# A change to a kernel

A Trainium2 kernel in raw Bass. Each change is traced through the code before it is run; then its result is given, and at the end why.

## The inputs

The reference program's inputs, by name, type and shape:

~~~text
x: float32 [6250, 256]
src: int32 [100000]
dst: int32 [100000]
edge_attr_16: float32 [100000, 16]
edge_attr_4: float32 [100000, 4]
L0_gnn_W_n: float32 [256, 256]
L0_gnn_attn_l: float32 [8, 32, 4]
L0_gnn_attn_r: float32 [8, 32, 4]
L0_gnn_attn_m: float32 [8, 16, 4]
L1_gnn_pW0: float32 [256, 256]
L1_gnn_pb0: float32 [256]
L1_gnn_lW0: float32 [256, 256]
L1_gnn_lb0: float32 [256]
L1_gnn_rW0: float32 [256, 256]
L1_gnn_pW1: float32 [256, 256]
L1_gnn_pb1: float32 [256]
L1_gnn_lW1: float32 [256, 256]
L1_gnn_lb1: float32 [256]
L1_gnn_rW1: float32 [256, 256]
L1_gnn_pW2: float32 [256, 256]
L1_gnn_pb2: float32 [256]
L1_gnn_lW2: float32 [256, 256]
L1_gnn_lb2: float32 [256]
L1_gnn_rW2: float32 [256, 256]
L1_gnn_ln_w: float32 [256]
L1_gnn_ln_b: float32 [256]
~~~

## The kernel

This version passes the check below. Parts that the changes do not touch are left out, as marked.

~~~python
import numpy as np
import concourse.bass as bass
from concourse import mybir
from contextlib import ExitStack
from itertools import count
fp32 = mybir.dt.float32
int32 = mybir.dt.int32
ALU = mybir.AluOpType
ACT = mybir.ActivationFunctionType
AX = mybir.AxisListType
P = 128
N, E, D = 6250, 100000, 256
HEADS, HD, KINDS, FEATS = 8, 32, 4, 16
LAYERS = 3
BLOCKS = -(-N // P)
TILES = 7
# ... lines 17 to 28 stand in the diff
DELAY = 2
STARTS = [SUPER * q // GROUP for q in range(GROUP)]
GROUPS = BLOCKS // GROUP
assert BLOCKS == GROUP * GROUPS and CHUNKS == SUPER * SUPERS and SUPERS == GROUPS
HW = HD + 1
WIDE = HEADS * HW
DENSE = 1536
HALF = 512
PASSES = DENSE // HALF
DENSE_BLOCKS = DENSE // P
PASS_BLOCKS = HALF // P
PITCH = N * P // E
WIDTH = 6
MARGIN = (P - WIDTH * PITCH) // 2
LAST_TILE = -(-E // P)
FIRST_TILE = (DENSE - MARGIN) // PITCH
WORK = -(-(LAST_TILE - FIRST_TILE) // WIDTH)
OWN = FIRST_TILE + -(-(DENSE - PITCH * FIRST_TILE + MARGIN) // (WIDTH * PITCH)) * WIDTH
TURNED = 3 * P
PLACES = CHUNKS * TILES
PLACE_OFF = -FIRST_TILE % WIDTH
PLACE_GROUPS = -(-(PLACES + PLACE_OFF) // WIDTH)
assert PITCH * E == N * P and PITCH * FIRST_TILE + MARGIN <= DENSE
RUN = 48
# ... lines 53 to 57 left out
LINE = CHUNKS * TILES
REAL = E - (P - 1) * LINE
REACH = P + 2 * RUN
SPAN = OWN + 2 * RUN
# ... lines 62 to 69 stand in the diff
LN_EPS = 1e-5
NORM_EPS = 1e-12
SLOPE = 0.2
ROOT_SEED = float(0x5f3759df)
# ... lines 74 to 79 left out
        self.sem, self.buffers = sem, buffers
    def done(self, n):
        return self.buffers + n + 1
    def free(self, n):
        return n + 1
def phase(nc, name, **sems):
    stack = ExitStack()
    made = Mem()
    made.of = {}
    name = f"{name}{next(PHASE_NUMBERS)}"
    for key, buffers in sems.items():
        sem = nc.alloc_semaphore(f"{name}_{key}")
        made.of[key] = sem if buffers is None else Count(sem, buffers)
        if buffers:
            nc.gpsimd.sem_inc(sem, buffers)
    handles = [c.sem if isinstance(c, Count) else c for c in made.of.values()]
    def clear():
        nc.clear_and_free_semaphores(handles)
        nc.all_engine_barrier()
    stack.callback(clear)
    nc.all_engine_barrier()
    return stack, stack.enter_context(nc.Block()), made.of
# ... lines 102 to 106 left out
def setup(nc, m, a):
    stack, block, s = phase(nc, "setup", zeroed=0, iota=0, loaded=None, tr_w=0, wt_done=0, fold=0, done_v=0, dv=0, conv=0,
# ... lines 109 to 111 left out
    with stack:
# ... lines 113 to 124 left out
        def _(sp):
# ... lines 126 to 141 left out
            sp.dma_start(m.right_dram[BLOCKS * P:TABLE], m.zeros).then_inc(s["zstored"], 16)
            sp.wait_ge(s["flag_far"].sem, 1)
            sp.dma_start(m.flag_dram[RUN:RUN + CHUNKS * CHUNK].rearrange("(p n) -> p n", p=P), m.lin_f).then_inc(s["fstored"], 16)
# ... lines 145 to 154 left out
            sp.dma_start(m.keys_dram[RUN + P * P:RUN + P * OWN].rearrange("(t e) -> t e", e=P),
                         m.key_rest[0:OWN - P]).then_inc(s["key_put"], 16)
            sp.dma_start(m.keys_dram[0:RUN].rearrange("(o e) -> o e", o=1), m.no_key[0:1]).then_inc(s["key_put"], 16)
            sp.dma_start(m.keys_dram[RUN + P * OWN:].rearrange("(o e) -> o e", o=1), m.no_key[0:1]).then_inc(s["key_put"], 16)
# ... lines 159 to 181 left out
        loads = 16 * (1 + TILES + 5 * LAYERS + 2 + 10 + 2 * HEADS)
        @block.vector
        def _(dve):
# ... lines 185 to 189 left out
            nc.vector.memset(m.zeros, 0.0).then_inc(s["zrows"].sem, 1)
# ... lines 191 to 194 left out
            nc.vector.tensor_scalar(m.ident[:], m.step[:], 0.0, None, ALU.is_equal).then_inc(s["dv"].sem, 1)
            dve.wait_ge(s["loaded"], loads)
# ... lines 197 to 233 left out
            nc.vector.tensor_copy(m.w_node[:, :, D:D + 2 * HEADS * KINDS],
                                  m.ps[:, 2:4, 0:2 * HEADS * KINDS]).then_inc(s["done_v"].sem, 1)
# ... lines 236 to 243 left out
        def _(pe):
            pe.wait_ge(s["odd"].sem, 3)
            nc.tensor.matmul(m.ps[0:1, 4, 0:1], m.odd[:], m.ones[:], start=True, stop=True).then_inc(s["odd_sum"].sem, 1)
            pe.wait_ge(s["loaded"], loads)
# ... lines 248 to 285 left out
def node_features(nc, m, a):
    stack, block, s = phase(nc, "nodes", x0=None, x1=None, ln_stats=0, ln_mv=0, ln_sqrt=0, ln_rstd=0, ln_shift=0, h=2, trans=2, ht=1,
                            mm=GROUP, evac=4, stored=None, out_free=1, zero=0)
    x_g, table, right = group_rows(a["x"]), group_rows(m.table0), group_rows(m.right_dram[0:BLOCKS * P])
    with stack:
# ... lines 291 to 297 left out
        def _(pool):
            with pool.Fori(0, GROUPS) as g:
                pool.wait_ge(s["evac"].sem, s["evac"].done((g + 1) * GROUP - 1))
                group_dma(pool, table, g, m.table_rows, store=True).then_inc(s["stored"], 16)
                group_dma(pool, right, g, m.right_rows, store=True).then_inc(s["stored"], 16)
# ... lines 303 to 333 left out
        def _(act):
            def norm(g, b, turn):
                act.wait_ge(s["ln_mv"].sem, s["ln_mv"].done(g))
                nc.scalar.activation(m.std[:, b, :], m.mv[:, b, :, 1], ACT.Sqrt, bias=m.eps_ln[:, 0:1]).then_inc(s["ln_sqrt"].sem, 1)
                act.wait_ge(s["ln_shift"].sem, s["ln_shift"].done(g))
                act.wait_ge(s["trans"].sem, s["trans"].free(g))
                for j in range(GROUP):
                    last = nc.scalar.activation(m.h[:, b, j, :], m.x_in[:, b, j, :], ACT.Relu,
                                                bias=m.shift[:, b, j:j + 1], scale=m.rstd[:, b, j:j + 1])
# ... lines 343 to 364 left out
        at = c * TILES + t
# ... lines 366 to 372 left out
def count_piece(nc, dve, m, s, piece):
# ... lines 374 to 377 left out
    counted, before = s["counted"].sem, 5 * r - 2 if r else 0
    if kind == 0:
# ... lines 380 to 383 left out
        nc.vector.tensor_tensor(m.same.rearrange("p (s i) -> p s i", s=RUN_PART),
                                m.keys[:, None, 0:SWEEP].to_broadcast([P, RUN_PART, SWEEP]),
                                moved(m.keys[:], RUN_PART * r + 1, [[1, RUN_PART], [1, SWEEP]]), ALU.is_equal).then_inc(counted, 1)
# ... lines 387 to 396 left out
def place_cells(nc, dve, m, s):
# ... lines 398 to 400 left out
    nc.vector.scalar_tensor_tensor(m.later, m.later, NOWHERE, m.keys[:, RUN:RUN + OWN], ALU.mult, ALU.add).then_inc(counted, 1)
# ... lines 402 to 424 left out
        last = nc.tensor.transpose(m.ps[:, bank, k * P:(k + 1) * P], rows[:, k * P:(k + 1) * P], m.ident[:])
# ... lines 426 to 430 left out
def project_relu(nc, act, m, s, n):
    act.wait_ge(s["evac"].sem, s["evac"].done(n))
    nc.scalar.activation(m.b_msg[:], m.b_msg[:], ACT.Relu).then_inc(s["relu"].sem, 1)
# ... lines 434 to 441 left out
        last = nc.tensor.matmul(m.ps[:, 5, :], m.b_hT[:, k * P:(k + 1) * P], m.w_pr[:, l, k, :], start=(k == 0), stop=(k == 1))
    last.then_inc(s["proj"].sem, 1)
def project_bias(nc, dve, m, s, l, n):
# ... lines 445 to 447 left out
    nc.vector.tensor_tensor(of_block(m.root, n), m.ps[:, 5, D:2 * D], m.bias[:, l, D:2 * D], ALU.add).then_inc(s["evac"].sem, 1)
# ... lines 449 to 463 left out
def norm_sqrt(nc, act, m, s, n):
    act.wait_ge(s["mv"].sem, s["mv"].done(n))
    nc.scalar.activation(m.b_std[:], m.b_mv[:, 1:2], ACT.Sqrt, bias=m.eps_ln[:, 0:1]).then_inc(s["std"].sem, 1)
def norm_apply(nc, act, m, s, rows, func, n):
    act.wait_ge(s["shift"].sem, s["shift"].done(n))
    act.wait_ge(s["h_free"].sem, s["h_free"].free(n))
    nc.scalar.activation(m.b_h[:], rows, func, bias=m.b_shift[:, 0:1], scale=m.b_rstd[:, 0:1]).then_inc(s["h"].sem, 1)
# ... lines 471 to 473 left out
def inverse_sqrt(nc, dve, m, s, n):
    newton, at = s["newton"].sem, newton_steps(n)
    y, half, cube = m.b_inv_norm[:], m.b_half[:], m.b_cube[:]
    nc.vector.tensor_scalar(half, m.b_norm2[:], -0.5, None, ALU.mult)
    nc.vector.tensor_scalar(y.bitcast(int32), m.b_norm2[:].bitcast(int32), 1, None, ALU.logical_shift_right).then_inc(newton, 1)
    dve.wait_ge(newton, at[0])
    nc.vector.tensor_scalar(y.bitcast(int32), y.bitcast(int32), -1.0, ROOT_SEED, ALU.mult, ALU.add).then_inc(newton, 1)
# ... lines 481 to 484 left out
        last = nc.vector.scalar_tensor_tensor(y, cube, 1.5, y, ALU.add, ALU.mult)
        last.then_inc(newton if i + 2 < NEWTON else s["inv_norm"].sem, 1)
class AttentionNodes:
# ... lines 488 to 518 left out
    def vector(nc, dve, m, s):
# ... lines 520 to 522 left out
        def second(n):
# ... lines 524 to 537 left out
            nc.vector.tensor_tensor(m.b_o[:].rearrange("p (h c) -> p h c", c=HD), heads[:, :, 0:HD],
                                    m.b_weight[:, :, None].to_broadcast([P, HEADS, HD]), ALU.mult).then_inc(s["norm"].sem, 1)
# ... lines 540 to 557 left out
class LayerNodes:
# ... lines 559 to 589 left out
                pe.wait_ge(s["at"].sem, s["at"].free(n))
# ... lines 591 to 593 left out
                pe.wait_ge(s["at"].sem, s["at"].done(n))
# ... lines 595 to 631 left out
    def scalar(self, nc, act, m, s):
# ... lines 633 to 640 left out
                nc.scalar.activation(m.b_aT[:], m.ps[:, 0, 0:D], ACT.Copy).then_inc(s["at"].sem, 1)
        def second(n):
            if there(n):
                act.wait_ge(s["o"].sem, s["o"].done(n))
                nc.scalar.activation(m.b_ey[:], m.b_o[:], ACT.Square, accum_out=m.b_norm2[:, 0:1]).then_inc(s["norm2"].sem, 1)
                if not self.final:
                    act.wait_ge(s["inv_norm"].sem, s["inv_norm"].done(n))
                    act.wait_ge(s["htrans"].sem, s["htrans"].free(n))
                    nc.scalar.activation(m.b_h[:], m.b_o[:], ACT.Silu, scale=m.b_inv_norm[:, 0:1]).then_inc(s["h"].sem, 1)
# ... lines 650 to 653 left out
def nodes_alone(nc, m, a, name, nodes):
    stack, block, s = phase(nc, name, **nodes.sems)
# ... lines 656 to 681 left out
    for part in range(PASSES):
# ... lines 683 to 713 left out
def chunk_tiles(q):
    at = FIRST_TILE + q * WIDTH
    return range(at, min(at + WIDTH, LAST_TILE))
def landed(u):
    return 16 * sum(len(chunk_tiles(v % WORK)) for v in range(u % RING, u + 1, RING))
def window_base(q):
    return PITCH * FIRST_TILE - MARGIN + q * WIDTH * PITCH
def ring_pieces(at, cols):
    pieces = []
    while cols > 0:
        some = min(cols, TURNED - at % TURNED)
        pieces.append((at % TURNED, some))
# ... lines 726 to 732 stand in the diff
                            lmm=1, o=1, norm2=0, floor=0, newton=0, inv_norm=0, h=1,
                            htrans=1, ht=1, proj=1, evac=1, relu=0, put0=None, put1=None,
                            stats=0, mv=0, square=0, length=0, shift=0, kept0=None, kept1=None, biased=0, scaled=0, out=1,
# ... lines 736 to 745 left out
    with stack:
        @block.gpsimd
        def _(pool):
            for w in sweeps:
                table_done(pool, w.l)
                for q in range(WORK):
                    u = w.chunk0 + q
                    k = u % RING
                    if u >= RING:
                        pool.wait_ge(s["summed"].sem, s["summed"].done(u - RING))
                    for j, t in enumerate(chunk_tiles(q)):
                        pool.indirect_dma_start(m.wide_ring[:, k, j, :], None, m.tables[w.l],
                                                bass.IndirectOffsetOnAxis(ap=m.src[:, t:t + 1], axis=0)).then_inc(s[f"rows{k}"], 16)
        @block.sync
        def _(sp):
            def stream(w, d):
# ... lines 762 to 764 left out
                sp.dma_start(m.a_rows[:, k, :], m.adj[j * P:(j + 1) * P, half * HALF:(half + 1) * HALF]).then_inc(s[f"stream{k}"], 16)
# ... lines 766 to 804 left out
        def _(pe):
            def sweep_step(w, d):
                u = w.step0 + d
                k, j = u % STREAM, d % BLOCKS
                pe.wait_ge(s[f"stream{k}"], 32 * (u // STREAM + 1))
                if j == 0:
                    pe.wait_ge(s["turned"].sem, s["turned"].free(w.pass0 + d // BLOCKS))
# ... lines 812 to 832 left out
            def combine(w, i, q=None):
# ... lines 834 to 836 left out
                if w.dense(i):
                    pe.wait_ge(s["turned"].sem, s["turned"].done(w.pass0 + n // PASS_BLOCKS))
# ... lines 839 to 861 left out
            for w in sweeps:
# ... lines 863 to 866 left out
                def chunk(q):
# ... lines 868 to 879 left out
                    pe.wait_ge(s[f"rows{u % RING}"], landed(u))
# ... lines 881 to 898 left out
        def _(dve):
            def compare(w, q):
                u, tiles = w.chunk0 + q, chunk_tiles(q)
                dve.wait_ge(s["summed"].sem, s["summed"].free(u))
                nc.vector.tensor_tensor(m.wide_hot[:, u % 2, 0:len(tiles), :], m.iota_ps[:, None, :].to_broadcast([P, len(tiles), P]),
                                        m.dst_at[:, tiles[0]:tiles[-1] + 1][:, :, None].to_broadcast([P, len(tiles), P]),
                                        ALU.is_equal).then_inc(s["onehot"].sem, 1)
# ... lines 906 to 988 left out
        def _(act):
            def keep(w, q):
                u = w.chunk0 + q
                act.wait_ge(s["summed"].sem, s["summed"].done(u))
                act.wait_ge(s["flipped"].sem, s["flipped"].free(u))
                nc.scalar.activation(m.kept_sums[:, u % 2, :], m.ps[:, 6 + u % 2, 0:D], ACT.Copy).then_inc(s["kept"].sem, 1)
            def first(w, i):
# ... lines 996 to 1002 left out
                if w.there(i - 2):
                    u = w.slot0 + i - 2
                    act.wait_ge(s["evac"].sem, s["evac"].done(u))
                    nc.scalar.activation(m.l_msg[:, u % 2, :], m.l_msg[:, u % 2, :], ACT.Relu).then_inc(s["relu"].sem, 1)
            def second(w, i):
# ... lines 1008 to 1010 left out
                if not w.final:
# ... lines 1012 to 1015 left out
                    nc.scalar.activation(m.b_h[:], m.b_o[:], ACT.Silu, scale=m.b_inv_norm[:, 0:1]).then_inc(s["h"].sem, 1)
# ... lines 1017 to 1023 left out
                nc.scalar.activation(m.l_msg[:, i % 2, :], m.b_o[:], ACT.Identity, bias=m.b_shift[:, 0:1],
                                     scale=m.b_inv_norm[:, 0:1]).then_inc(s["h"].sem, 1)
            def turn(w, part):
# ... lines 1027 to 1032 left out
                last.then_inc(s["turned"].sem, 1)
            for w in sweeps:
                turns = 0
                def chunk(q):
# ... lines 1037 to 1040 left out
                    keep(w, q)
                    if i is not None:
                        second(w, i)
                    if turns < PASSES and steps_done(q) >= (turns + 1) * BLOCKS:
                        turn(w, turns)
# ... lines 1046 to 1054 stand in the diff
                            keys=None, zeros=0, zeroed=None, counted=0, built=None)
# ... lines 1056 to 1062 stand in the diff
        slot_at[SUPER * g + STARTS[q] + 2] = n
    slot_at[CHUNKS], slot_at[CHUNKS + 1] = BLOCKS - 2, BLOCKS - 1
    assert len(slot_at) == BLOCKS and max(slot_at) == CHUNKS + 1
    steps = CHUNKS + 6
    def at_step(c, later):
        n = slot_at.get(c - later)
        return [] if n is None else [n]
# ... lines 1070 to 1072 left out
    def edges_in(eng, c):
        eng.wait_ge(s[f"edges{c % EDGES}"], 16 * loads * (c // EDGES + 1))
    def rows_in(eng, c):
        eng.wait_ge(s[f"rows{c % RING}"], 16 * TILES * (c // RING + 1))
    def score_at(c):
        return HEADS + c % SLOTS * TILES * HEADS
    with stack:
        @block.gpsimd
        def _(pool):
            placed = 0
            for c in range(CHUNKS):
# ... lines 1084 to 1094 stand in the diff
            pool.wait_ge(s["built"], 16 * OWN)
        @block.sync
        def _(sp):
# ... lines 1098 to 1115 stand in the diff
                    stored(sp, c)
                sp.wait_ge(s["kept"].sem, s["kept"].done(c))
                sp.dma_start(m.sums[bass.ds(at, P)], m.sums_out[:, c % 2, :]).then_inc(s[f"store{c % 2}"], 16)
            def sums_in(n):
# ... lines 1120 to 1125 left out
                sp.wait_ge(s["x1"].sem, s["x1"].done(n))
                sp.dma_start(block_rows(m.x1, n), m.b_o[:]).then_inc(s["x1_put"], 16)
            def message_out(n):
                sp.wait_ge(s["relu"].sem, s["relu"].done(n))
# ... lines 1130 to 1135 stand in the diff
                for n in range(BLOCKS):
# ... lines 1137 to 1143 stand in the diff
                        sp.wait_ge(s["zeros"].sem, 1)
                    sp.dma_start(block_rows(m.adj, c - ZERO_FROM).rearrange("p (k n) -> p k n", n=ZEROS),
                                 m.zero_rows[:, None, :].to_broadcast([P, DENSE // ZEROS, ZEROS])).then_inc(s["zeroed"], 16)
                if 0 < c <= CHUNKS:
                    window_out(c - 1)
                for n in at_step(c, 0):
                    x1_out(n)
                for n in at_step(c, 4):
# ... lines 1152 to 1158 left out
        def _(pe):
            def kinds_of(c):
                k = c % EDGES
                edges_in(pe, c)
                if c:
                    pe.wait_ge(s["masked"].sem, s["masked"].done(c - 1))
                nc.tensor.matmul(m.ps[:, 0, 0:TILES * 32], m.e_featT[:, k, :], m.attn_edge[:].rearrange("f t c -> f (t c)"),
                                 start=True, stop=False)
                pe.wait_ge(s["oht"].sem, s["oht"].done(c))
                for t in range(TILES):
                    last = nc.tensor.matmul(m.ps[:, 0, t * 32:(t + 1) * 32], m.one_hotT[:, t * P:(t + 1) * P],
                                            m.right[:, k, :], start=False, stop=False)
                last.then_inc(s["right"].sem, 1)
            def left_of(c):
                rows_in(pe, c)
                nc.tensor.matmul(m.ps[:, 0, 0:TILES * 32].rearrange("p (t n) -> p t n", t=TILES), m.ident[:],
                                 m.ring[:, c % RING, :, WIDE:ROW], start=False, stop=True).then_inc(s["kinds"].sem, 1)
            def to_heads(c):
                if c + 1 < CHUNKS:
                    pe.wait_ge(s["leaky"].sem, s["leaky"].done(c + 1))
                at, cols = score_at(c), TILES * HEADS
                nc.tensor.matmul(m.ps[0:cols, 1, 0:RUN], m.score[:, at - HEADS:at - HEADS + cols], m.ident[:, P - RUN:P],
                                 start=True, stop=True)
                nc.tensor.matmul(m.ps[0:cols, 1, RUN:RUN + P], m.score[:, at:at + cols], m.ident[:], start=True, stop=True)
                nc.tensor.matmul(m.ps[0:cols, 1, RUN + P:REACH], m.score[:, at + HEADS:at + HEADS + cols], m.ident[:, 0:RUN],
                                 start=True, stop=True).then_inc(s["xt"].sem, 1)
            def to_edges(c):
                cols = TILES * HEADS
                pe.wait_ge(s["bwd"].sem, s["bwd"].done(c))
                nc.tensor.transpose(m.ps[:, 1, 512 - cols:512], m.seg_max, m.ident[0:cols, 0:cols]).then_inc(s["mt"].sem, 1)
            def sum_tiles(c, tiles):
                parity, k = c % 2, c % RING
                if tiles[0] == 0:
                    pe.wait_ge(s["denoms"].sem, s["denoms"].done(c))
                    pe.wait_ge(s["weighed"].sem, s["weighed"].done(c))
                    pe.wait_ge(s["onehot"].sem, s["onehot"].done(c))
                    pe.wait_ge(s["kept"].sem, s["kept"].free(c))
                for t in tiles:
                    last = nc.tensor.matmul(m.ps[:, 6 + parity, 0:SUMC], m.one_hot[:, parity, t, :], m.ring[:, k, t, 0:SUMC],
                                            start=(t == 0), stop=(c == 0 and t == TILES - 1))
                if tiles[-1] < TILES - 1:
                    return
                if c:
                    pe.wait_ge(s["kept"].sem, s["kept"].done(c - 1))
                    pe.wait_ge(s["shifted"].sem, s["shifted"].done(c - 1))
                    last = nc.tensor.matmul(m.ps[:, 6 + parity, 0:SUMC], m.shift_mat[:, parity, :], m.sums_out[:, 1 - parity, :],
                                            start=False, stop=True)
                last.then_inc(s["summed"].sem, 1)
# ... lines 1207 to 1211 left out
            def project(n):
                pe.wait_ge(s["ht"].sem, s["ht"].done(n))
                if n:
                    pe.wait_ge(s["evac"].sem, s["evac"].done(n - 1))
                for k in range(2):
# ... lines 1217 to 1250 stand in the diff
                kinds4 = m.ps[:, 0, 0:TILES * 32].rearrange("p (t h n) -> p t h n", t=TILES, n=KINDS)
                prod4 = m.kinds.rearrange("p (t h n) -> p t h n", t=TILES, n=KINDS)
                mask4 = m.e_mask[:, k, :].rearrange("p (t n) -> p t n", n=KINDS)[:, :, None, :].to_broadcast([P, TILES, HEADS, KINDS])
                edges_in(dve, c)
                dve.wait_ge(s["kinds"].sem, s["kinds"].done(c))
                nc.vector.tensor_tensor(prod4, kinds4, mask4, ALU.mult).then_inc(s["masked"].sem, 1)
                dve.wait_ge(s["masked"].sem, s["masked"].done(c))
                nc.vector.tensor_reduce(m.score0, m.kinds.rearrange("p (f n) -> p f n", n=KINDS), AX.X, ALU.add).then_inc(s["red"].sem, 1)
                dve.wait_ge(s["red"].sem, s["red"].done(c))
                last = nc.vector.scalar_tensor_tensor(m.score[:, at:at + cols], m.score0, SLOPE, m.score0, ALU.mult, ALU.max)
                if c % SLOTS == 0:
                    tile = m.score0[:, 0:HEADS]
                    last = nc.vector.scalar_tensor_tensor(m.score[:, HEADS + SLOTS * cols:], tile, SLOPE, tile, ALU.mult, ALU.max)
                if c % SLOTS == SLOTS - 1:
                    tile = m.score0[:, cols - HEADS:]
                    last = nc.vector.scalar_tensor_tensor(m.score[:, 0:HEADS], tile, SLOPE, tile, ALU.mult, ALU.max)
                last.then_inc(s["leaky"].sem, 1)
                nc.vector.memset(m.ring[:, c % RING, :, WIDE:SUMC], 1.0)
            def run_maxima(c):
                k, cols = c % EDGES, TILES * HEADS
                edges_in(dve, c)
                dve.wait_ge(s["xt"].sem, s["xt"].done(c))
                forward = m.ps[0:cols, 1, REACH:2 * REACH]
                nc.vector.tensor_tensor_scan(forward, m.flags[:, k, 0:REACH], m.ps[0:cols, 1, 0:REACH],
                                             -FAR, ALU.add, ALU.max).then_inc(s["fwd"].sem, 1)
                dve.wait_ge(s["fwd"].sem, s["fwd"].done(c))
                nc.vector.tensor_tensor_scan(m.run_max[:, RUN:][:, ::-1], m.flags[:, k, RUN + 1:REACH + 1][:, ::-1],
                                             forward[:, RUN:][:, ::-1], -FAR, ALU.add, ALU.max).then_inc(s["bwd"].sem, 1)
            def below_max(c):
                at, cols = score_at(c), TILES * HEADS
                dve.wait_ge(s["mt"].sem, s["mt"].done(c))
                if c:
                    dve.wait_ge(s["denoms"].sem, s["denoms"].done(c - 1))
                nc.vector.tensor_tensor(m.diff, m.score[:, at:at + cols], m.ps[:, 1, 512 - cols:512],
                                        ALU.subtract).then_inc(s["diff"].sem, 1)
            def shifting(c):
                if c >= 2:
                    dve.wait_ge(s["summed"].sem, s["summed"].done(c - 2))
                nc.vector.tensor_scalar(m.shift_mat[:, c % 2, :], m.step_att, m.shift_by[:, c:c + 1], None,
                                        ALU.is_equal).then_inc(s["shifted"].sem, 1)
            def weigh(c):
                k = c % RING
                dve.wait_ge(s["expd"].sem, s["expd"].done(c))
                weights = m.weights[:, c % 2].rearrange("p (t h) -> p t h", h=HEADS)
                nc.vector.tensor_tensor(ring_heads[k][:, :, :, 0:HD], ring_heads[k][:, :, :, 0:HD],
                                        weights[:, :, :, None].to_broadcast([P, TILES, HEADS, HD]),
                                        ALU.mult).then_inc(s["weighed"].sem, 1)
            def node(n):
# ... lines 1299 to 1309 left out
                nc.vector.tensor_tensor(m.b_o[:].rearrange("p (h c) -> p h c", c=HD), heads[:, :, 0:HD],
                                        m.b_weight[:, :, None].to_broadcast([P, HEADS, HD]), ALU.mult).then_inc(s["norm"].sem, 1)
# ... lines 1312 to 1323 left out
            def biased(n):
                dve.wait_ge(s["proj"].sem, s["proj"].done(n))
                if n:
                    dve.wait_ge(s["put"], 16 * n)
# ... lines 1328 to 1347 stand in the diff
                        count_piece(nc, dve, m, s, piece)
                    elif piece == 3 * RUN_PARTS:
                        place_cells(nc, dve, m, s)
                for n in at_step(c, 1):
                    node_norm(n)
                for n in at_step(c, 0):
                    node(n)
                for n in at_step(c, 4):
# ... lines 1356 to 1366 stand in the diff
                act.wait_ge(s["diff"].sem, s["diff"].done(c))
                if c >= 2:
                    act.wait_ge(s["weighed"].sem, s["weighed"].done(c - 2))
# ... lines 1370 to 1375 stand in the diff
                for t in range(TILES):
                    at = c * TILES + t
                    last = nc.scalar.activation(m.one_hot[:, c % 2, t, :], m.iota_row[:], ACT.Abs,
                                                bias=m.dst_rel[:, at:at + 1], scale=-1.0)
                last.then_inc(s["apart"].sem, 1)
                act.wait_ge(s["apart"].sem, s["apart"].done(c))
                nc.scalar.activation(m.one_hot[:, c % 2], m.one_hot[:, c % 2], ACT.Relu, bias=1.0, scale=-1.0).then_inc(s["onehot"].sem, 1)
            def keep(c):
                act.wait_ge(s["summed"].sem, s["summed"].done(c))
                if c >= 2:
                    act.wait_ge(s[f"store{c % 2}"], 16 * (c // 2))
                nc.scalar.activation(m.sums_out[:, c % 2, :], m.ps[:, 6 + c % 2, 0:SUMC], ACT.Copy).then_inc(s["kept"].sem, 1)
            def normed(n):
# ... lines 1389 to 1391 left out
                nc.scalar.activation(m.b_h[:], m.b_o[:], ACT.Relu, bias=m.b_shift[:, 0:1],
                                     scale=m.b_inv_norm[:, 0:1]).then_inc(s["h"].sem, 1)
            def turned(n):
                act.wait_ge(s["htrans"].sem, s["htrans"].done(n))
                if n:
                    act.wait_ge(s["proj"].sem, s["proj"].done(n - 1))
                nc.scalar.activation(m.b_hT[:], m.ps[:, 4, 0:D], ACT.Copy).then_inc(s["ht"].sem, 1)
# ... lines 1399 to 1416 stand in the diff
    weigh = attend == "sum"
    tiles = CHUNKS * TILES
    with stack:
        @block.sync
        def _(sp):
            with sp.Fori(0, tiles) as t:
                sp.wait_ge(s["edges_free"].sem, s["edges_free"].free(t))
                sp.dma_start(m.g_dst_bc, m.dst_tiles[bass.ds(t, 1)].to_broadcast([P, P])).then_inc(s["edges"], 16)
# ... lines 1425 to 1427 left out
        def _(pool):
            with pool.Fori(0, tiles) as t:
# ... lines 1430 to 1432 left out
                if attend == "max":
                    pool.indirect_dma_start(m.g_right, None, m.right_dram,
                                            bass.IndirectOffsetOnAxis(ap=m.g_dst, axis=0)).then_inc(s["got"], 16)
                if attend == "sum":
                    pool.indirect_dma_start(m.g_max, None, m.max_dram,
                                            bass.IndirectOffsetOnAxis(ap=m.g_dst, axis=0)).then_inc(s["got"], 16)
                width = HEADS if attend == "max" else SUMC if weigh else D
# ... lines 1440 to 1467 left out
        def _(dve):
            with dve.Fori(0, tiles) as t:
                n = [0]
                def link(ins):
                    n[0] += 1
                    ins.then_inc(s["work"].sem, 1)
                    dve.wait_ge(s["work"].sem, total * t + n[0])
# ... lines 1475 to 1487 left out
                if attend == "max":
                    dve.wait_ge(s["scores"].sem, s["scores"].done(t))
                    kinds = m.g_kinds
# ... lines 1491 to 1503 left out
                    nc.vector.tensor_tensor(m.g_wide, wide, m.g_masked[:, None, :].to_broadcast([P, HEADS, P]), ALU.add).then_inc(s["same"].sem, 1)
# ... lines 1505 to 1523 left out
        if weigh:
            @block.scalar
            def _(act):
                with act.Fori(0, tiles) as t:
                    act.wait_ge(s["first"].sem, s["first"].done(t))
                    nc.scalar.activation(m.g_rows[:, 0:WIDE].rearrange("p (h c) -> p h c", c=HW)[:, :, HD],
                                         m.g_score, ACT.Exp, scale=1.0 / 3.0).then_inc(s["expd"].sem, 1)
def load_destinations(nc, m, a):
    stack, block, s = phase(nc, "dests", loaded=None)
# ... lines 1533 to 1537 left out
def any_start(nc, m, a, table, cols, value):
    stack, block, s = phase(nc, "fill", filled=0, stored=None)
# ... lines 1540 to 1549 left out
def build(nc, a):
# ... lines 1551 to 1564 left out
    m.dst_tiles = a["dst_edges"].rearrange("c (t e) -> (c t) e", e=P)
    with ExitStack() as ctx:
        def sb(name, shape, dt=fp32):
            return ctx.enter_context(nc.sbuf_tensor(name, shape, dt))
# ... lines 1569 to 1581 left out
        m.bias = sb("bias", [P, LAYERS, 2 * D])
# ... lines 1583 to 1587 left out
        m.window_p = sb("window_p", [P, CHUNKS])
# ... lines 1589 to 1599 left out
        at = [COUNT_ROOT * D]
        def part(space, cols, dt=fp32):
            view = space[:, at[0]:at[0] + cols]
            at[0] += cols
            return view if dt is fp32 else view.bitcast(dt)
        m.same = part(root, RUN_PART * SWEEP)
        m.later, m.earlier, m.some = part(root, OWN), part(root, OWN), part(root, OWN)
        m.zero_rows = root[:, BLOCKS * D - ZEROS:]
# ... lines 1608 to 1635 left out
        ring_cols = RING * TILES * ROW
        ring = sb("ring", [P, ring_cols])
        m.ring = ring[:].rearrange("p (k t c) -> p k t c", k=RING, t=TILES)
        m.hT = ring[:, 0:size].rearrange("p (j k n) -> p j k n", j=GROUP, k=2)
        m.table_rows = ring[:, size:size + GROUP * ROW].rearrange("p (j c) -> p j c", c=ROW)
        m.right_rows = ring[:, size + GROUP * ROW:size + GROUP * (ROW + 32)].rearrange("p (j c) -> p j c", c=32)
        assert ring_cols >= size + GROUP * (ROW + 32)
        at[0] = 0
        m.w_nodeT = part(ring, 2 * D).rearrange("p (j n) -> p j n", j=2)
        m.dst = part(ring, CHUNKS * TILES, int32)
        m.lin_a = part(ring, CHUNKS * TILES, int32)
        m.lin_b = part(ring, CHUNKS * TILES, int32)
        m.lin_f = part(ring, CHUNKS * TILES)
        m.first_all = part(ring, CHUNKS, int32)
        m.first_f = part(ring, CHUNKS)
        m.zeros = part(ring, HEADS * KINDS)
        m.last_all = part(ring, CHUNKS, int32)
        m.floor_all = part(ring, CHUNKS, int32)
        m.lin_c = part(ring, LINE, int32)
        m.far_flags = part(ring, 2 * RUN)
        m.key = part(ring, OWN)
        m.key_far = part(ring, OWN)
        m.key_rows = part(ring, P)
        m.key_rest = part(ring, P)
        m.no_key = part(ring, RUN)
        m.odd_all = part(ring, 2 * CHUNKS * TILES + 3 * CHUNKS + LINE)
# ... lines 1662 to 1665 left out
        m.odd_run = m.odd_all[:, CHUNKS * TILES + 3 * CHUNKS:CHUNKS * TILES + 3 * CHUNKS + LINE]
        m.odd_at = m.odd_all[:, CHUNKS * TILES + 3 * CHUNKS + LINE:]
        m.odd_low = part(ring, CHUNKS * TILES)
# ... lines 1669 to 1678 stand in the diff
        m.flags = part(work, EDGES * (REACH + 1))[0:TILES * HEADS].rearrange("p (k e) -> p k e", k=EDGES)
        m.e_mask = part(work, EDGES * TILES * KINDS).rearrange("p (k e) -> p k e", k=EDGES)
        m.right = part(work, EDGES * HEADS * KINDS).rearrange("p (k e) -> p k e", k=EDGES)
        m.kinds = part(work, TILES * 32)
        m.score0 = part(work, TILES * HEADS)
# ... lines 1684 to 1690 stand in the diff
        m.kept_sums = part(work, 2 * D).rearrange("p (k n) -> p k n", k=2)
# ... lines 1692 to 1699 stand in the diff
        m.g_same, m.g_masked = part(work, P), part(work, P)
        m.g_dst_bc = part(work, P, int32)
        m.g_featT = part(work, P)[0:FEATS]
        m.g_scoreT = part(work, P)[0:HEADS]
        m.g_wide = part(work, HEADS * P).rearrange("p (h e) -> p h e", h=HEADS)
        m.g_mask, m.g_right, m.g_kinds = part(work, KINDS), part(work, 32), part(work, 32)
        m.g_score0, m.g_score, m.g_max = part(work, HEADS), part(work, HEADS), part(work, HEADS)
        m.g_src, m.g_dst, m.g_once = part(work, 1, int32), part(work, 1, int32), part(work, 1, int32)
        m.g_dstf, m.g_dups = part(work, 1), part(work, 1)
# ... lines 1709 to 1715 stand in the diff
        irregular = nc.values_load(m.irregular[0:1, 0:1], min_val=0, max_val=3 * CHUNKS * CHUNK + P * 3 * CHUNKS)
        with nc.If(irregular < 1):
            attention(nc, m, a)
            layers(nc, m, a)
# ... lines 1720 to 1731 left out
def kernel(**inputs):
# ... lines 1733 to 1735 left out
    rows = CHUNKS * CHUNK
# ... lines 1737 to 1741 left out
    floor = np.zeros((1, CHUNKS + 1), np.int32)
# ... lines 1743 to 1776 left out
~~~

## The check

Each version is built for the chip and then run in the instruction-level simulator with its race detector on. The run must end, and the outputs must be finite and agree with the reference within bounds. A version can fail by a data race, a semaphore race, a deadlock, NaN or inf, wrong values, a read of memory that it has not written, or a refusal by the build. The simulator fills memory that was never written with NaN and refuses most reads of bytes that still belong to an earlier tile.

## Change 1, to the kernel above

~~~diff
--- before.py
+++ after.py
@@ -17,12 +17,13 @@
 CHUNK = TILES * P
 CHUNKS = -(-E // CHUNK)
 SLOTS = 4
-RING = 5
+RING = 6
 EDGES = 6
+ENDS = 3
+HELD = 5
 assert CHUNKS % SLOTS == 0
 TABLE = BLOCKS * P + P
 FALL = 128
-BEFORE = 4
 SUPER = 16
 SUPERS = CHUNKS // SUPER
 GROUP = 7
@@ -62,8 +63,7 @@
 SWEEP = OWN + RUN
 NOWHERE = float(1 << 24)
 STREAM = 6
-WORK_COLS = 9744
-ZERO_FROM, BUILD_FROM, BUILD_EACH = 1, 54, 4
+ZERO_FROM, BUILD_FROM = 1, 54
 ROW = WIDE + HEADS * KINDS
 SUMC = WIDE + 1
 FAR = 1.0e30
@@ -726,7 +726,7 @@
         at, cols = at + some, cols - some
     return pieces
 def layers(nc, m, a):
-    stack, block, s = phase(nc, "layers", rows0=None, rows1=None, rows2=None, rows3=None, rows4=None,
+    stack, block, s = phase(nc, "layers", rows0=None, rows1=None, rows2=None, rows3=None, rows4=None, rows5=None,
                             consts=0, places=None, onehot=0, summed=2, kept=2, flipped=2, merged=1,
                             stream0=None, stream1=None, stream2=None, stream3=None, stream4=None, stream5=None,
                             streamed=STREAM, turned=1,
@@ -1046,9 +1046,10 @@
                         turns += 1
                 w.walk(chunk, lambda i: first(w, i), lambda i: second(w, i))
 def attention(nc, m, a):
-    stack, block, s = phase(nc, "attend", rows0=None, rows1=None, rows2=None, rows3=None, rows4=None,
+    stack, block, s = phase(nc, "attend", rows0=None, rows1=None, rows2=None, rows3=None, rows4=None, rows5=None,
+                            ends0=None, ends1=None, ends2=None,
                             edges0=None, edges1=None, edges2=None, edges3=None, edges4=None, edges5=None, consts=0,
-                            oht=0, right=1, kinds=1, masked=0, red=0, leaky=0, xt=1, fwd=0, bwd=0, mt=1, diff=1,
+                            distance=0, oht=0, right=1, kinds=1, masked=0, red=0, leaky=0, xt=1, fwd=0, bwd=0, mt=1, diff=1,
                             expd=2, denoms=0, weighed=0, apart=0, onehot=0, shifted=0, summed=2, kept=2, store0=None, store1=None,
                             sums=None, floors=0, recips=0, norm=0, x1=0, stats=0, mv=0, var=0, newton=0, inv_norm=0, shift=0,
                             h=0, x1_put=None, htrans=0, ht=0, proj=0, evac=0, relu=0, put=None,
@@ -1056,7 +1057,7 @@
     featT = a["edge_attr_16"]
     mask = a["edge_attr_4"]
     ring_heads = [m.ring[:, k, :, 0:WIDE].rearrange("p t (h c) -> p t h c", c=HW) for k in range(RING)]
-    loads = 5
+    loads = 4
     slot_at = {}
     for n in range(BLOCKS - 2):
         g, q = divmod(n + 2, GROUP)
@@ -1084,11 +1085,11 @@
                 if c >= RING:
                     pool.wait_ge(s["summed"].sem, s["summed"].done(c - RING))
                 gather_chunk(pool, m, s, c, c % RING, ROW, m.table0)
-                if c >= BUILD_FROM and placed < OWN:
+                if c >= BUILD_FROM:
                     if not placed:
                         pool.wait_ge(s["counted"].sem, COUNTED + 2)
                         pool.wait_ge(s["zeroed"], 16 * BLOCKS)
-                    last = min(OWN, placed + BUILD_EACH)
+                    last = OWN * (c + 1 - BUILD_FROM) // (CHUNKS - BUILD_FROM)
                     place_edges(pool, m, s, range(placed, last))
                     placed = last
             assert placed == OWN
@@ -1098,18 +1099,21 @@
             def load(c):
                 k = c % EDGES
                 if c >= EDGES:
-                    sp.wait_ge(s["oht"].sem, s["oht"].done(c - EDGES))
                     sp.wait_ge(s["right"].sem, s["right"].done(c - EDGES))
                     sp.wait_ge(s["masked"].sem, s["masked"].done(c - EDGES))
                     sp.wait_ge(s["bwd"].sem, s["bwd"].done(c - EDGES))
                 first = window(sp, m, c)
                 sem = s[f"edges{k}"]
-                sp.dma_start(m.dst_bc[:, k, :], a["dst_edges"][c:c + 1].to_broadcast([P, CHUNK])).then_inc(sem, 16)
                 sp.dma_start(m.right[:, k, :], m.right_dram[bass.ds(first, P)]).then_inc(sem, 16)
                 sp.dma_start(m.e_featT[:, k, :], featT[c:c + 1].rearrange("o f e -> (o f) e")).then_inc(sem, 16)
                 sp.dma_start(m.e_mask[:, k, :], mask[c:c + 1].rearrange("o p n -> (o p) n")).then_inc(sem, 16)
                 sp.dma_start(m.flags[:, k, :], bass.AP(tensor=m.flag_dram.tensor, offset=m.flag_dram.offset + c * CHUNK,
                                                        ap=[[P, TILES], [0, HEADS], [1, REACH + 1]])).then_inc(sem, 16)
+            def load_ends(c):
+                k = c % ENDS
+                if c >= ENDS:
+                    sp.wait_ge(s["oht"].sem, s["oht"].done(c - ENDS))
+                sp.dma_start(m.dst_bc[:, k, :], a["dst_edges"][c:c + 1].to_broadcast([P, CHUNK])).then_inc(s[f"ends{k}"], 16)
             def window_out(c):
                 at = window(sp, m, c)
                 if c:
@@ -1130,6 +1134,8 @@
                 sp.dma_start(block_rows(m.tables[0], n), m.b_msg[:]).then_inc(s["put"], 16)
             for c in range(EDGES - 1):
                 load(c)
+                if c < ENDS:
+                    load_ends(c)
             sp.dma_start(m.keys[:], bass.AP(tensor=m.keys_dram.tensor, offset=m.keys_dram.offset,
                                             ap=[[OWN, P], [1, SPAN]])).then_inc(s["keys"], 16)
             def after_store(c):
@@ -1137,7 +1143,11 @@
                     if load_after(n) == c:
                         sums_in(n)
             for c in range(steps):
+                if c == 0:
+                    load_ends(ENDS)
+                    load_ends(ENDS + 1)
                 if c + EDGES - 1 < CHUNKS:
+                    load_ends(c + EDGES - 1)
                     load(c + EDGES - 1)
                 if ZERO_FROM <= c < ZERO_FROM + BLOCKS:
                     if c == ZERO_FROM:
@@ -1217,34 +1227,27 @@
                     last = nc.tensor.matmul(m.ps[:, 5, :], m.b_hT[:, k * P:(k + 1) * P], m.w_pr[:, 0, k, :],
                                             start=(k == 0), stop=(k == 1))
                 last.then_inc(s["proj"].sem, 1)
-            kinds_of(0)
-            left_of(0)
-            kinds_of(1)
-            for c in range(steps):
-                if c + 1 < CHUNKS:
-                    left_of(c + 1)
+            for c in range(-4, steps):
                 if 0 < c <= CHUNKS:
-                    sum_tiles(c - 1, range(BEFORE))
-                if c < CHUNKS:
-                    to_heads(c)
-                if c + 2 < CHUNKS:
-                    kinds_of(c + 2)
-                if c < CHUNKS:
-                    to_edges(c)
-                if 0 < c <= CHUNKS:
-                    sum_tiles(c - 1, range(BEFORE, TILES))
+                    sum_tiles(c - 1, range(HELD, TILES))
+                if 0 <= c + 1 < CHUNKS:
+                    to_heads(c + 1)
+                if 0 <= c + 3 < CHUNKS:
+                    kinds_of(c + 3)
+                if 0 <= c < CHUNKS:
+                    sum_tiles(c, range(2))
+                if 0 <= c + 1 < CHUNKS:
+                    to_edges(c + 1)
+                if 0 <= c + 3 < CHUNKS:
+                    left_of(c + 3)
+                if 0 <= c < CHUNKS:
+                    sum_tiles(c, range(2, HELD))
                 for n in at_step(c, 3):
                     project(n)
                 for n in at_step(c, 2):
                     turn(n)
         @block.vector
         def _(dve):
-            def other_side(c):
-                edges_in(dve, c)
-                if c:
-                    dve.wait_ge(s["right"].sem, s["right"].done(c - 1))
-                nc.vector.tensor_tensor(m.one_hotT, m.dst_bc[:, c % EDGES, :], m.window_ps[:, c:c + 1].to_broadcast([P, CHUNK]),
-                                        ALU.is_equal).then_inc(s["oht"].sem, 1)
             def score_of(c):
                 k = c % EDGES
                 at, cols = score_at(c), TILES * HEADS
@@ -1328,20 +1331,16 @@
                 nc.vector.tensor_tensor(m.b_msg[:], m.ps[:, 5, 0:D], m.bias[:, 0, 0:D], ALU.add)
                 nc.vector.tensor_tensor(m.root[:, n, :], m.ps[:, 5, D:2 * D], m.bias[:, 0, D:2 * D], ALU.add).then_inc(s["evac"].sem, 1)
             nc.vector.memset(m.score, 0.0)
-            nc.vector.tensor_copy(m.window_ps, m.window_p[:])
+            nc.vector.memset(m.zero_rows, 0.0).then_inc(s["zeros"].sem, 1)
             nc.vector.tensor_copy(m.step_att, m.step[:]).then_inc(s["consts"].sem, 1)
             dve.wait_ge(s["consts"].sem, 1)
-            other_side(0)
-            other_side(1)
-            nc.vector.memset(m.zero_rows, 0.0).then_inc(s["zeros"].sem, 1)
-            score_of(0)
-            for c in range(steps):
-                if c + 1 < CHUNKS:
-                    score_of(c + 1)
-                if c + 2 < CHUNKS:
-                    other_side(c + 2)
-                if c < CHUNKS:
-                    run_maxima(c)
+            for c in range(-4, steps):
+                if 0 <= c + 2 < CHUNKS:
+                    score_of(c + 2)
+                if 0 <= c < CHUNKS:
+                    weigh(c)
+                if 0 <= c + 1 < CHUNKS:
+                    run_maxima(c + 1)
                 if c >= COUNT_FROM and (c - COUNT_FROM) % 2 == 0:
                     piece = (c - COUNT_FROM) // 2
                     if piece < 3 * RUN_PARTS:
@@ -1356,11 +1355,10 @@
                     if n == BLOCKS - ZEROS // D:
                         dve.wait_ge(s["zeroed"], 16 * BLOCKS)
                     biased(n)
-                if c < CHUNKS:
-                    below_max(c)
-                    if c:
-                        shifting(c)
-                    weigh(c)
+                if 0 <= c + 1 < CHUNKS:
+                    below_max(c + 1)
+                    if c + 1:
+                        shifting(c + 1)
         @block.scalar
         def _(act):
             def soften(c):
@@ -1370,6 +1368,14 @@
                 nc.scalar.activation(m.weights[:, c % 2], m.diff, ACT.Exp, scale=1.0 / 3.0).then_inc(s["expd"].sem, 1)
                 nc.scalar.activation(ring_heads[c % RING][:, :, :, HD], m.diff.rearrange("p (t h) -> p t h", h=HEADS), ACT.Exp,
                                      scale=1.0 / 3.0).then_inc(s["denoms"].sem, 1)
+            def other_side(c):
+                act.wait_ge(s[f"ends{c % ENDS}"], 16 * (c // ENDS + 1))
+                if c:
+                    act.wait_ge(s["right"].sem, s["right"].done(c - 1))
+                nc.scalar.activation(m.one_hotT, m.dst_bc[:, c % ENDS, :], ACT.Abs, bias=m.window_p[:, c:c + 1],
+                                     scale=-1.0).then_inc(s["distance"].sem, 1)
+                act.wait_ge(s["distance"].sem, s["distance"].done(c))
+                nc.scalar.activation(m.one_hotT, m.one_hotT, ACT.Relu, bias=1.0, scale=-1.0).then_inc(s["oht"].sem, 1)
             def own_side(c):
                 if c >= 2:
                     act.wait_ge(s["summed"].sem, s["summed"].done(c - 2))
@@ -1399,18 +1405,21 @@
             def positive(n):
                 act.wait_ge(s["evac"].sem, s["evac"].done(n))
                 nc.scalar.activation(m.b_msg[:], m.b_msg[:], ACT.Relu).then_inc(s["relu"].sem, 1)
-            for c in range(steps):
-                if c < CHUNKS:
-                    own_side(c)
-                    soften(c)
+            for c in range(-4, steps):
+                if 0 < c <= CHUNKS:
+                    keep(c - 1)
+                for n in at_step(c, 3):
+                    turned(n)
+                if 0 <= c + 1 < CHUNKS:
+                    own_side(c + 1)
+                if 0 <= c + 4 < CHUNKS:
+                    other_side(c + 4)
+                for n in at_step(c, 4):
+                    positive(n)
                 for n in at_step(c, 1):
                     normed(n)
-                if 0 < c <= CHUNKS:
-                    keep(c - 1)
-                for n in at_step(c, 2):
-                    turned(n)
-                for n in at_step(c, 4):
-                    positive(n)
+                if 0 <= c + 1 < CHUNKS:
+                    soften(c + 1)
 def any_tile(nc, m, a, name, cols, table, into, attend):
     stack, block, s = phase(nc, name, edges=None, edges_free=1, index=0, got=None, scores=0, sT=0, sTc=0, rowmax=0,
                             same=0, first=0, uniq=0, work=0, ready=0, put=None, summed=0, merged=0, expd=0)
@@ -1669,10 +1678,13 @@
         m.base_all = part(ring, PLACE_GROUPS * WIDTH)
         m.place = m.base_all[:, PLACE_OFF:PLACE_OFF + PLACES]
         assert at[0] <= ring_cols
-        work = sb("attention_work", [P, WORK_COLS])
+        attend_cols = CHUNK + ENDS * CHUNK + EDGES * P + REACH + EDGES * (REACH + 1 + TILES * KINDS + HEADS * KINDS) \
+            + TILES * 32 + 2 * TILES * HEADS + SLOTS * TILES * HEADS + 2 * HEADS
+        layer_cols = STREAM * D + 2 * HALF + 2 * WIDTH * P + 2 * D + 2 * TURNED + 2 * D + CHUNKS * TILES
+        work = sb("attention_work", [P, max(attend_cols, layer_cols)])
         at[0] = 0
         m.one_hotT = part(work, CHUNK)
-        m.dst_bc = part(work, EDGES * CHUNK, int32).rearrange("p (k e) -> p k e", k=EDGES)
+        m.dst_bc = part(work, ENDS * CHUNK, int32).rearrange("p (k e) -> p k e", k=ENDS)
         m.e_featT = part(work, EDGES * P)[0:TILES * FEATS].rearrange("p (k e) -> p k e", k=EDGES)
         m.run_max = part(work, REACH)[0:TILES * HEADS]
         m.seg_max = m.run_max[:, RUN:RUN + P]
@@ -1684,7 +1696,6 @@
         m.score = part(work, SLOTS * TILES * HEADS + 2 * HEADS)
         m.diff = part(work, TILES * HEADS)
         at[0] = 0
-        m.a_rows = part(work, STREAM * HALF).rearrange("p (k e) -> p k e", k=STREAM)
         m.m_rows = part(work, STREAM * D).rearrange("p (k e) -> p k e", k=STREAM)
         m.agg_t = part(work, 2 * HALF).rearrange("p (k e) -> p k e", k=2)
         m.wide_hot = part(work, 2 * WIDTH * P).rearrange("p (k t n) -> p k t n", k=2, t=WIDTH)
@@ -1692,8 +1703,11 @@
         m.turned_sums = part(work, 2 * TURNED).rearrange("p (k n) -> p k n", k=2)
         m.l_msg = part(work, 2 * D).rearrange("p (k n) -> p k n", k=2)
         m.dst_at = part(work, CHUNKS * TILES)
-        m.wide_ring = ring[:, 0:RING * WIDTH * D].rearrange("p (k t c) -> p k t c", k=RING, t=WIDTH)
-        assert RING * WIDTH * D <= ring_cols
+        assert at[0] == layer_cols
+        at[0] = 0
+        m.wide_ring = part(ring, RING * WIDTH * D).rearrange("p (k t c) -> p k t c", k=RING, t=WIDTH)
+        m.a_rows = part(ring, STREAM * HALF).rearrange("p (k e) -> p k e", k=STREAM)
+        assert at[0] <= ring_cols
         at[0] = 0
         m.g_scores = root[:, 0:CHUNKS * TILES * HEADS].rearrange("p (t h) -> p t h", h=HEADS)
         m.g_rows, m.g_old = part(work, ROW), part(work, SUMC)
@@ -1709,7 +1723,7 @@
         m.dst_all = part(work, CHUNKS * TILES, int32)
         m.ps = ctx.enter_context(nc.psum_tensor("ps", [P, 8, 512], fp32))
         m.weights = m.ps[:, 2, 0:2 * 64].rearrange("p (k e) -> p k e", k=2)[:, :, 0:TILES * HEADS]
-        m.step_att, m.window_ps = m.ps[:, 3, 0:P], m.ps[:, 3, P:P + CHUNKS]
+        m.step_att = m.ps[:, 3, 0:P]
         m.iota_ps = m.ps[:, 1, 0:P]
         setup(nc, m, a)
         node_features(nc, m, a)
~~~

### Trace

1. Hunks in order.
 - Constants: RING 5→6, new ENDS=3 and HELD=5; BEFORE, WORK_COLS and BUILD_EACH go.
 - `layers` and `attention` gain rows5; attention gains ends0..2 and `distance`; `loads` 5→4.
 - Pool: the placing quota becomes a proportion.
 - SP: `dst_bc` loads move into `load_ends`, 3 slots.
 - PE: new loop from -4, skewed, with sum_tiles split at 2 and 5.
 - DVE: `other_side` and `window_ps` removed; weigh moves earlier, below_max and run_maxima go to c+1.
 - ACT: gains `other_side`; its order changes.
 - Layout: work is sized by sums, `a_rows` moves to the ring, bank 3 loses window_ps.

2. Layout. attend_cols = 896+2688+768+224+1710+224+112+224+16 = 6862. The parts one_hotT through diff add to the same. The layer parts 1536+1024+1536+512+768+512+784 = 6672 meet `assert at[0] == layer_cols`. Ring: 6·7·296 = 12432 columns; wide_ring 9216 + a_rows 3072 = 12288 fits. The ring grows 8288 bytes and work shrinks from 9744 to 6862 columns, so the total falls.

3. Pool quota. OWN = 187+12 = 199. At c=54, 199·1//58 = 3, so the guard `if not placed` runs once; at c=111, 199·58//58 = 199, meeting `assert placed == OWN`. Does the `counted` wait at c=54 starve DVE? Gathers to 54 are issued; score_of(55) sits at DVE step 53, so place_cells must come by step 52 (formerly 53). COUNT_FROM and RUN_PARTS are left out, so this remains open.

4. The ends ring. Prologue loads 0,1,2; at SP c=0, load_ends(3) waits oht of 0 and load_ends(4) oht of 1. ACT step -4 does other_side(0); step -3 does other_side(1), waiting right of 0, which PE gives at its step -3 from kinds_of(0). At step 50, load_ends(55) waits oht of 52, done at ACT step 48. Each slot has its own semaphore, and a slot's next load waits for oht, so 16*(c//ENDS+1) is met by its own DMA. The chain starts and continues.

5. other_side on ACT: SBUF int32 in, SBUF bias `window_p`, Abs, then Relu(1-x). Integers this small are exact, giving 0 or 1. The read-after-write on the same engine is held by `act.wait_ge(s["distance"].sem, ...)`. The overwrite of one_hotT against PE's reads is held by `right.done(c - 1)`.

6. Deadlock at a middle step 50. PE: sum_tiles(49,5..6); to_heads(51) needs leaky 52 (DVE step 50); kinds_of(53) needs masked 52 and oht 53 (ACT step 49); sum_tiles(50,0..1) needs weighed 50 (DVE step 50, from expd 50 at ACT step 49); to_edges(51) needs bwd 51 (DVE step 50, after xt 51). left_of(53) needs rows 53, whose gather waits only summed 47. ACT keep(49) needs summed 49, first on PE. No printed wait points forward into a cycle.

7. Banks 0, 2, 3, 6 and 7. Bank 0: kinds_of waits `masked`, so DVE's read has ended. Bank 2: soften(c+1) writes after diff(c+1), which follows weigh(c) on DVE; weigh waits `expd`. Bank 3 is DVE's only. Banks 6/7: opening group c waits kept of c-2, and group c-1 was closed earlier, in the other bank.

8. Score slots. to_heads(c+1) reads slots c, c+1, c+2. score_of(c+4) reuses slot c at DVE step c+2, after run_maxima(c+1) waited xt at step c. Closed.

9. Bank 1 is shared by xt columns 0..223, forward 224..447 and the transposed maxima 456..511. PE writes it in to_heads and to_edges; DVE reads it in run_maxima and below_max. What keeps to_heads(x) after below_max(x-1)? Printed wait in to_heads: `if c + 1 < CHUNKS:` then `leaky.done(c + 1)`. For x=51: leaky 52 comes from DVE step 50, after below_max(50) at step 49. Ordered through the DVE queue.

10. Last trip, CHUNKS=112, x=111. The guard 112<112 is false, so to_heads(111) waits on nothing. In the old order sum_tiles(110, range(BEFORE)) stood before to_heads(111) in PE step 111 and waited denoms 110; soften(110) waits diff 110, which closed below_max(110). In the new order to_heads(111) is in PE step 110, and sum_tiles(110, range(2)) comes after it.

11. Every PE wait just before it, then:
 - Step 109: to_heads(110) waits leaky 111 (DVE step 109, score_of, before below_max(110) in that step).
 - sum_tiles(109,0..1) waits denoms 109, weighed 109, onehot 109 and an older kept. weigh(109) precedes below_max(110); denoms 109 needs only diff 109.
 - to_edges(110) waits bwd 110, from run_maxima(110), again earlier than below_max(110).
 - left_of(112) is absent; sum_tiles(109,2..4) has no wait.
 - Last slots are 107, 109, 111, 112, 113. Step 109 has no project (slot 106), and turn takes slot 107. Its waits are left out; the matching h comes from ACT step 108, fed by DVE step 108.
 - Step 110: sum_tiles(109,5..6) waits kept of 108 and `shifted.done(108)`, which is shifting(109) because shifting starts at 1, so DVE step 108.
 None proves below_max(110) complete.

12. Is it a real overlap? below_max(110) reads `m.ps[:, 1, 512 - cols:512]` on 128 partitions, released by mt of to_edges(110). to_heads(111) writes `m.ps[0:cols, 1, ...]`, partitions 0..55, same bank. At DVE step 109 node(n) for slot 109 stands between run_maxima(110) and below_max(110), so the read is late while PE has five short matmuls left. The columns differ, but the Trainium skill's PSUM page says a TensorE write and a VectorE read in one bank and quadrant collide even at disjoint columns, and must be guarded by bank. Quadrants 0 and 1 are shared.

13. Could the first matmul's start flag harm values? It clears bits, not data, so the maxima stay; the fault is order, not arithmetic.

14. Remaining: the layers' six-slot ring uses rows5 in both `landed` and the pool; `a_rows` is loaded by that phase before its stream wait, after a barrier. Nothing printed fails there.

15. Weighing. The unseen count schedule in step 3 is a possible deadlock only. The missing order between below_max(110) and to_heads(111) follows from printed waits on every schedule, apart from turn's hidden lines, which concern older work. The forecast is a bank-1 conflict between PE and DVE at the last chunk, reported as a data race.

Verdict before the run: it fails with a data race (chance of passing: 14 in 100).

### Result

The version failed with a data race.

~~~text
PsumBankConflict: PSUM bank conflict (core 0): DVE READ(ps) and the earlier PE WRITE(ps) both use PSUM bank 1, partitions 0-31, and nothing orders them: the earlier instruction is PE instruction #2719 and engine DVE is only synchronized with PE instructions through #2708.
Prior Instruction I-12734 :  PE Matmult out=[dt.float32@ps_set+688:[[4096, 56], [1, 48]]] in=[dt.float32@ident_set:[[128, 128], [1, 48]], dt.float32@attention_work_set+6750:[[6862, 128], [1, 56]]] start_tensor_calc=True stop_tensor_calc=True tile_size=(128, 64) tile_position=(0, 0)  update:S[attend2_xt]++1
Current Instruction I-17038 : DVE TensorTensor wait:S[attend2_denoms]>=110 out=[dt.float32@attention_work_set+6806:[[6862, 128], [1, 56]]] in=[dt.float32@attention_work_set+6686:[[6862, 128], [1, 56]], dt.float32@ps_set+968:[[4096, 128], [1, 56]]] op=AluOpType.subtract  update:S[attend2_diff]++1
~~~

## Trying a fix

Step 10 found it. The wait `denoms` >= 110 and score column 6686 name below_max(110); PE's third matmul, reading column 6750 and raising `xt`, is to_heads(111). A repair must make that last to_heads wait for `diff` of chunk 110; the guard skips only this chunk.

~~~diff
--- before.py
+++ after.py
@@ -1187,4 +1187,6 @@
                 if c + 1 < CHUNKS:
                     pe.wait_ge(s["leaky"].sem, s["leaky"].done(c + 1))
+                else:
+                    pe.wait_ge(s["diff"].sem, s["diff"].done(c - 1))
                 at, cols = score_at(c), TILES * HEADS
                 nc.tensor.matmul(m.ps[0:cols, 1, 0:RUN], m.score[:, at - HEADS:at - HEADS + cols], m.ident[:, P - RUN:P],
~~~

`diff.done(110)` is 112, reached when below_max(110) ends its bank-1 read. That read needs `mt` of 110, from to_edges(110), which PE issues before the wait, and `denoms` of 109, so no cycle forms. Chunk 111's increment follows the wait through `mt`. No space total changes. The risk left is a second fault in the attention tail or in `layers`, where `a_rows` and the six-slot ring have not yet been reached. Chance of passing: 80 in 100.

The patched version deadlocked.

~~~text
DeadlockException: Deadlock detected!
simulate(): machine quiescent with 8 timeline(s) still parked — deadlock:
  Core 0: DVE waits for ACT, ACT waits for DVE.
  The program has branches, so an instruction said to be still to come may never run.
  Core 0: DVE is stuck at I-17171 (TensorTensor, kernel.py:1315): attend2_h (Sem149) is 47 and must be >= 48. ACT I-20047 (Activation, kernel.py:1400) would add 1, but comes 2 instructions after I-20044, where ACT is stuck; 1 more instruction would add to it.
  Core 0: ACT is stuck at I-20044 (Activation, kernel.py:1409): attend2_evac (Sem154) is 45 and must be >= 46. DVE I-17177 (TensorTensor, kernel.py:1334) would add 1, but comes 4 instructions after I-17171, where DVE is stuck; 3 more instructions would add to it.
[cut]
~~~

### A second try, on top of the first

The run shows the first fault gone; another that it hid now stands. The message, cut at its end, has DVE wait for `h` 48 at the `b_o` multiply of node(48), added by normed(47). ACT is stuck in positive(45), needing `evac` 46 from biased(45). Slots 109, 112 and 113 hold nodes 45, 47 and 48, so all meet in step 113. DVE issues node(48) before biased(45); the change makes ACT issue positive(45) before normed(47), formerly the reverse. That closes the ring. Only the last slots are adjacent; step 112 has the adjacent pair 111 and 112 but no node at slot 108. A repair must let normed precede positive. Swapping the two ACT loops does so; putting biased before node on DVE would reorder two node loops whose order the change left as it was.

~~~diff
--- before.py
+++ after.py
@@ -1417,8 +1417,8 @@
                 if 0 <= c + 4 < CHUNKS:
                     other_side(c + 4)
+                for n in at_step(c, 1):
+                    normed(n)
                 for n in at_step(c, 4):
                     positive(n)
-                for n in at_step(c, 1):
-                    normed(n)
                 if 0 <= c + 1 < CHUNKS:
                     soften(c + 1)
~~~

In step 113 normed(47) needs only node_norm(47), which precedes node(48) on DVE, and likely turn(46), which PE can issue. Then node(48), biased(45) and positive(45) follow. Steps 114 to 117 close likewise, since turned still leads its step on ACT. No wait, count or space changes. The risk left is the unreached `layers` phase, with `a_rows` in the ring and `rows5`. Chance of passing: 80 in 100.

The patched version passed the check.

The run passed: both orders hold in the simulator, though the patched version was not run on a chip. The patch cures both faults, with one PE wait and the old order of `normed` before `positive`. It gives up the overlap of the last `to_heads` with `below_max(110)`, and the change's placing of `positive`. The swap ran only with the wait in place. The second forecast's `turn(46)` guesses at left-out waits of `normed`. The "must" in each try is too strict: as far as the printed code shows, a wait for `denoms` of chunk 110 would order the last `to_heads` too, and `biased` ahead of `node` on DVE would also open the ring; neither was run.

## Why change 1 failed

Before the change, `sum_tiles(c - 1, range(BEFORE))` stood ahead of `to_heads(c)` on PE and waited for `denoms`, which follows `diff` of the same chunk. That covered the last chunk, whose own wait is skipped.

The rule, named by the message, is also on the Trainium skill's PSUM page: a TensorE write and a VectorE read in one bank and quadrant collide when they overlap in time, even at disjoint columns, raise an error and can return wrong data. On hardware the result could therefore be wrong if the two overlap; this was not run there.

The second fault is a cycle between two in-order queues. An instruction that waits holds back everything behind it on its engine, so two queues deadlock when each has the awaited producer behind its own waiting instruction. Before the change, ACT issued `normed` ahead of `positive` in each step, which let DVE pass `node` and reach `biased`.

The trace in hindsight. The forecast of a bank-1 race was right, by the right cause, but it named one fault and the run of the first try showed a second. Step 10 decided the race, by finding that the last `to_heads` has no wait and that the old `sum_tiles` had supplied the order; step 11 closed the other waits.

Step 6 looked for a deadlock only at step 50, a middle step. Step 11 lists the slots 109, 112 and 113 that close the cycle at step 113, but the order of ACT's node loops, which step 1 notes only as "its order changes", was not traced there. The wait of `node` for `h` stands in left-out lines, so that half of the cycle is known from the message alone.

Step 12 is false in one number: "PE has five short matmuls left". The printed code gives six between `to_edges(110)` and `to_heads(111)`: tiles 2 to 4, tiles 5 and 6, and the shift matmul, besides the instructions of `turn`. Step 11 is loose in "denoms 109 needs only diff 109": `soften(109)` also waits for `weighed` of 107, which is older than `below_max(110)` and changes nothing.

Step 3 stayed open on left-out lines, and step 11 set aside the hidden waits of `turn`; the message confirms that they order nothing here. The possible deadlock of step 3 is a schedule that the patched version shares, and that version ran to its end in the simulator.

To carry over. When a software pipeline is reordered, run the last trip of each guarded wait such as `if c + 1 < CHUNKS:` and check which neighbouring instruction's wait had covered the skipped one, counting PSUM by bank and quadrant. Trace the deadlock check through the last trips too, where the spacing of the slots changes.
